# A change to a kernel

A Trainium2 kernel in Tile for eight cores. Each change is traced through the code before it is run; then its result is given, and at the end why.

## The inputs

From the reference program:

~~~python
kernel_name = 'mk_flamingo_gated_d1_seqx_r8_186647'
~~~

The reference program's inputs, by name, type and shape, before any split over the cores:

~~~text
x: bfloat16 [32, 128, 128]
ctx_768: bfloat16 [32, 77, 96]
g_xattn: bfloat16 [1]
g_ffn: bfloat16 [1]
L0_xattn_norm_g: bfloat16 [128]
L0_xattn_norm_b: bfloat16 [128]
L0_xattn_tnorm_g: bfloat16 [96]
L0_xattn_tnorm_b: bfloat16 [96]
L0_xattn_Wq: bfloat16 [128, 128]
L0_xattn_bq: bfloat16 [128]
L0_xattn_Wk: bfloat16 [96, 128]
L0_xattn_bk: bfloat16 [128]
L0_xattn_Wv: bfloat16 [96, 128]
L0_xattn_bv: bfloat16 [128]
L0_ffn_w_router: bfloat16 [128, 8]
L0_ffn_w1: bfloat16 [8, 128, 128]
L0_ffn_w2: bfloat16 [8, 128, 128]
~~~

## The kernel

This version passes the check below.

~~~python
import math
from contextlib import ExitStack
from concourse import mybir
BF = mybir.dt.bfloat16
HF = mybir.dt.float16
F32 = mybir.dt.float32
AF = mybir.ActivationFunctionType
OP = mybir.AluOpType
AX = mybir.AxisListType
ET = mybir.EngineType
EPS = 1e-5
GROUPS = [[0], [1], [2, 3]]
VGROUPS = [[0], [1], [2, 3]]
UPIECES = [(0, 4), (4, 6), (6, 8)]
ORDER = """
hct@H hbq@H iden@G hx1@H msk0@G cen_@D hbv@H msk1@G cen32_@G hw1@H mask_@A htb_@G hx0@H stc.3@D id32@G stc.2@D hnb@H
hg1@G agc.2@D stc.1@D hbk@H stc.0@D hg0@G hwv@H stx.2@D agc.0@D stx.3@D dm.0@P htg_@G hwq@H lnc.0@A agx.3@D agc.3@D
agc.1@D dm.1@P hng@H rsc.0@A stx.1@D lnc.1@A zc_.0@D hwk@H dm.2@P agx.1@D rsc.1@A agx.2@D lnc.2@A hw2@H dm.3@P zc_.1@D
lnx.2@A tc_.0@P rsc.2@A stx.0@D hwr@H rsx.2@A tc_.1@P lnx.1@A dm.4@P zc_.2@G agx.0@D zx_.2@D rsx.1@A pw_.0@P tg0@A
zc_.3@D lnx.0@A tx_.2@P tg1@D dm.5@P cT_.0@D ngf@G rsx.0@A tgf@G w1c_.0@A tc_.2@P tg2@D zx_.0@G tg3@D pv.0@P pc.0@P tg4@D
cT_.1@A zx_.3@D pw_.1@P va.0@A ck.0@D pc.1@P kbd_.0.1@D w1c_.1@A tx_.0@P kbd_.0.2@G tx_.3@P tc_.3@P pv.1@P xT_.0@D dm.6@P
cT_.2@D va.1@A dm.7@P wr32_@G px.0@P xT_.2@A ck.1@D kbd_.0.3@G pc.2@P kbd_.1.1@D xk.0@A kbd_.1.2@D px.3@P ck.2@A
kbd_.1.3@G kbd_.0.0@D S1.0.2@P zx_.1@D xk.3@A S1.0.0@P mx.0.2@D tx_.1@P kbd_.2.2@G pwr@P mx.0.0@D xT_.1@A pv.2@P S1.0.3@P
kbd_.3.1@D kbd_.3.3@G va.2@A px.1@P mx.0.3@D wrc_@A S1.3.1@P S1.0.1@P xk.1@D kbd_.1.0@G nT.0.1@P S1.3.3@P mx.0.1@D
ne.0.1@A S1.1.3@P mx.3.3@D kbd_.2.1@G S2.0.2@P nT.0.0@P mx.1.3@D S1.1.1@P S1.1.2@P ne.0.0@A S2.0.3@P kbd_.2.0@G ex.0.2@A
mx.1.1@D S2.0.0@P mx.1.2@D ex.0.3@A S2.0.1@P kbd_.3.2@G PV.0.2@P mx.3.1@D ex.0.0@A nT.1.1@P PV.0.3@P S1.1.0@P ne.1.1@D
kbd_.3.0@G px.2@P ex.0.1@A kbd_.2.3@D mx.1.0@D S2.1.3@P xk.2@A S1.3.2@P PV.0.0@P ex.1.3@A nT.1.0@P mx.3.2@D S1.3.0@P
S1.2.0@P ne.1.0@A S2.1.2@P mx.3.0@D PV.1.3@P nT.3.1@P PV.0.1@P mx.2.0@D ex.1.2@A S2.1.1@P nT.3.0@P rec.0@D dm.8@P
ex.1.1@A S1.2.2@P x1m.0@D PV.1.2@P S1.2.3@P x1a.0@D ne.3.1@A S2.1.0@P mx.2.2@D tr.0@P PV.1.1@P ex.1.0@A bn.0@D S2.3.2@P
mx.2.3@D S1.2.1@P S2.3.3@P ex.3.2@A ne.3.0@D PV.1.0@P z32.0@D nT.2.1@P ex.3.3@A S2.3.0@P ne.2.1@D z2T.0@G pl.0@P ag.0@D
mx.2.1@D ex.3.0@A S2.2.2@P mxl.0@D ph.0.0@P lm.0@D ln2.0@A rec.1@D nT.2.0@P PV.3.2@P ex.2.2@A S2.3.1@P x1m.1@D PV.3.3@P
ne.2.0@D ph.0.1@P ex.3.1@A x1a.1@G PV.2.2@P S2.2.0@P re2.0@A tr.1@P bn.1@D ex.2.0@A PV.3.1@P S2.2.3@P z32.1@D PV.3.0@P
ag.1@D exx.0@A ph.0.2@P z2T.1@G pl.1@P rec.3@D ln2.1@A me.0@D p1a.0@G S2.2.1@P ex.2.3@A mxl.1@D PV.2.0@P u.0.1@D ex.2.1@A
lm.1@D ph.1.0@P p1r.0@D x1m.3@D ph.1.1@P re2.1@A p1b.0@G u.0.0@D PV.2.1@P PV.2.3@P exx.1@A ph.1.2@P u.0.2@A x1a.3@G
me.1@D rec.2@D pu.0.0@P p1a.1@G u.1.2@A x1m.2@D tr.3@P bn.3@D pu.0.1@P x1a.2@D z32.3@A sq.0.0@A bn.2@D z2T.3@G pl.3@P
p1r.1@D ag.2@D tr.2@P ag.3@D sq.0.1@A p1b.1@G mxl.3@D w2_.0.0@P lm.3@D u.1.1@D ph.3.1@P z32.2@A ln2.3@A w2_.0.1@P u.1.0@D
z2T.2@G re2.3@A pu.1.1@P exx.3@A ph.2.2@P ob_.0@D pl.2@P ln2.2@A p1a.3@G ph.3.0@P me.3@D re2.2@A mxl.2@D bc.0@G pu.1.0@P
u.3.1@A lm.2@D p1r.3@D ph.2.0@P u.3.0@D p1b.3@G ph.3.2@P exx.2@A ph.2.1@P sq.1.0@A u.3.2@D p1a.2@G pu.3.0@P sq.1.1@A
me.2@D w2_.1.0@P u.2.1@D pu.3.1@P sq.3.0@A u.2.2@D w2_.1.1@P u.2.0@D sq.3.1@A pu.2.1@P w2_.3.0@P ob_.1@D sq.2.1@A
pu.2.0@P p1r.2@D w2_.3.1@P p1b.2@G sq.2.0@A ob_.3@D bc.1@G w2_.2.0@P bc.3@G w2_.2.1@P ob_.2@D bc.2@G
""".split()
def input_shard_spec():
    c = ("core_a", "core_b", "hbm")
    return {"x": (c, None, None), "ctx_768": (c, None, None)}
def kernel(tc, ins, outs):
    nc = tc.nc
    x, ctx = ins["x"], ins["ctx_768"]
    out = outs[0]
    NB, T, D = 4, 128, 128
    N, L, H, E = 77, 96, 16, 8
    scale = 1.0 / 8.0 ** 0.5
    eng = {"D": nc.vector, "G": nc.gpsimd, "A": nc.scalar, "H": nc.sync}
    with (
        ExitStack() as ctxs,
        tc.sbuf_pool(name="const", bufs=1) as cp,
        tc.psum_pool(name="ps", bufs=8) as pp,
    ):
        nc.scalar.preload_act_table_set("natural_log_exp_and_others")
        ob = [cp.tile([T, D], BF, name=f"ob{b}") for b in range(NB)]
        every = [cp.tile([64, 8, 2 * D], BF, name=f"every{i}") for i in range(NB)]
        cc = ctxs.enter_context(tc.collective(replica_groups=[list(range(8))], shared_outs=[e[:] for e in every], sems=NB))
        ctxs.enter_context(tc.manual_schedule(engines={ET.PE, ET.DVE, ET.Activation, ET.Pool, ET.SP}))
        xt = [cp.tile([T, D], BF, name="xt0"), cp.tile([T, NB - 1, D], BF, name="xt1")]
        xb = lambda b: xt[0][:] if b == 0 else xt[1][:, b - 1, :]
        ct = cp.tile([N, NB, L], BF, name="ct")
        wq = cp.tile([D, 2, 128], BF, name="wq")
        wk = cp.tile([L + 1, 2, 128], BF, name="wk")
        wv = cp.tile([L + 1, D], BF, name="wv")
        wr = cp.tile([D, E], BF, name="wr")
        w1 = cp.tile([D, E, D], BF, name="w1")
        w2 = cp.tile([D, E, D], BF, name="w2")
        tgb = cp.tile([L, 2], BF, name="tgb")
        ngb = cp.tile([D, 2], BF, name="ngb")
        bq = cp.tile([D, 2, 128], BF, name="bq")
        ones = cp.tile([D, T], HF, name="ones")
        gx = cp.tile([128, 2], BF, name="gx")
        col = lambda k: ins[k].rearrange("(p o) -> p o", o=1)
        row = lambda k: ins[k].rearrange("(o d) -> o d", o=1)
        LOADS = {
            "hct": (ct[:], ctx.rearrange("b n l -> n b l")),
            "hx0": (xt[0][:], x[0]),
            "hx1": (xt[1][:], x[1:NB].rearrange("b t d -> t b d")),
            "hwk": (wk[:L, :, 0:64], ins["L0_xattn_Wk"].rearrange("l (a k) -> l a k", a=2)),
            "hbk": (wk[L:L + 1, :, 0:64], ins["L0_xattn_bk"].rearrange("(o a k) -> o a k", o=1, a=2)),
            "hwq": (wq[:, :, 0:64], ins["L0_xattn_Wq"].rearrange("l (a k) -> l a k", a=2)),
            "hbq": (bq[0:1, :, 0:64], ins["L0_xattn_bq"].rearrange("(o a k) -> o a k", o=1, a=2)),
            "hng": (ngb[:, 0:1], col("L0_xattn_norm_g")),
            "hnb": (ngb[:, 1:2], col("L0_xattn_norm_b")),
            "htg_": (tgb[:, 0:1], col("L0_xattn_tnorm_g")),
            "htb_": (tgb[:, 1:2], col("L0_xattn_tnorm_b")),
            "hwv": (wv[:L, :], ins["L0_xattn_Wv"][:, :]),
            "hbv": (wv[L:L + 1, :], row("L0_xattn_bv")),
            "hwr": (wr[:], ins["L0_ffn_w_router"][:, :]),
            "hw1": (w1[:], ins["L0_ffn_w1"].rearrange("e c d -> c e d")),
            "hw2": (w2[:], ins["L0_ffn_w2"].rearrange("e d c -> d e c")),
            "hg0": (gx[:, 0:1], row("g_xattn").to_broadcast([128, 1])),
            "hg1": (gx[:, 1:2], row("g_ffn").to_broadcast([128, 1])),
        }
        warm = cp.tile([128, 512], HF, name="warm")
        ident = cp.tile([128, 128], HF, name="ident")
        msk = cp.tile([D, 8], HF, name="msk")
        epst = cp.tile([128, 4], F32, name="epst")
        cT = [cp.tile([L + 1, len(g), N], HF, name=f"cT{i}") for i, g in enumerate(GROUPS)]
        vaug = [cp.tile([N, len(g), H, 9], HF, name=f"vaug{i}") for i, g in enumerate(VGROUPS)]
        nm = [[cp.tile([T, 72], HF, name=f"nm{i}{a}") for a in range(2)] for i in range(2)]
        nc.vector.memset(wk[:, :, 64:128], 0.0)
        nc.vector.memset(wk[L:L + 1, :, 64:72], 1.0)
        nc.vector.memset(wq[:, :, 64:128], 0.0)
        nc.vector.memset(bq[:], 0.0)
        nc.vector.memset(ones[:], 1.0)
        nc.vector.memset(ident[:], 1.0)
        nc.vector.memset(msk[:], 1.0)
        nc.vector.memset(warm[:], 0.0)
        nc.vector.memset(epst[:, 0:1], EPS)
        nc.vector.memset(epst[:, 1:2], EPS * EPS)
        nc.vector.memset(epst[:, 2:3], -math.log(2.0))
        for t in cT:
            nc.vector.memset(t[L:L + 1], 1.0)
        for t in vaug:
            nc.vector.memset(t[:, :, :, 8], 1.0)
        for t in nm[0] + nm[1]:
            nc.vector.memset(t[:, 0:64], 0.0)
        def psum(shape, dt, name):
            return pp.tile(shape, dt, name=name, tag="g")
        pw = psum([128, 512], F32, "pw")
        for i in range(7):
            nc.tensor.matmul(pw[:], lhsT=warm[:, 0:128], rhs=warm[:], start=True, stop=True)
        zc = cp.tile([N, NB, L], HF, name="zc")
        zx = cp.tile([T, NB, D], HF, name="zx")
        kT = [cp.tile([D, 2, len(g), N], HF, name=f"kT{i}") for i, g in enumerate(GROUPS)]
        xT = [cp.tile([D, len(g), T], HF, name=f"xT{i}") for i, g in enumerate(GROUPS)]
        q2 = [cp.tile([D, 2, T], HF, name=f"q2{b}") for b in range(NB)]
        mask = cp.tile([D, 8, N], HF, name="mask")
        kbd = [[cp.tile([D, 4, N], HF, name=f"kbd{b}{p}") for p in range(4)] for b in range(NB)]
        gof = {b: (g, i) for g, bs in enumerate(GROUPS) for i, b in enumerate(bs)}
        vof = {b: (g, i) for g, bs in enumerate(VGROUPS) for i, b in enumerate(bs)}
        tg = cp.tile([128, 2], F32, name="tg")
        wr32 = cp.tile([D, E], F32, name="wr32")
        wrc = cp.tile([D, E], F32, name="wrc")
        w1c = [cp.tile([D, 4, D], HF, name=f"w1c{j}") for j in range(2)]
        cen = cp.tile([128, 128], HF, name="cen")
        cen32 = cp.tile([128, 128], F32, name="cen32")
        ident32 = cp.tile([128, 128], F32, name="ident32")
        W = {}
        def sb(key, shape, dt):
            if key not in W:
                W[key] = cp.tile(shape, dt, name="_".join(str(k) for k in key))
            return W[key]
        def pt(key, shape, dt):
            if key not in W:
                W[key] = psum(shape, dt, "_".join(str(k) for k in key))
            return W[key]
        def copy(e, dst, src):
            if e == "A":
                nc.scalar.activation(out=dst, in_=src, func=AF.Identity)
            else:
                eng[e].tensor_copy(out=dst, in_=src)
        OPS = {}
        def op(f):
            OPS[f.__name__] = f
            return f
        @op
        def dm(e, k): nc.tensor.matmul(pw[:], lhsT=warm[:, 0:128], rhs=warm[:], start=True, stop=True)
        @op
        def iden(e):
            nc.gpsimd.affine_select(out=ident[:], in_=ident[:], pattern=[[-1, 128]], base=0,
                                    channel_multiplier=1, compare_op=OP.is_equal, fill=0.0)
        @op
        def msk0(e):
            nc.gpsimd.affine_select(out=msk[0:64], in_=msk[0:64], pattern=[[-8, 8]], base=0,
                                    channel_multiplier=1, compare_op=OP.is_ge, fill=0.0)
            nc.gpsimd.affine_select(out=msk[64:128], in_=msk[64:128], pattern=[[-1, 8]], base=0,
                                    channel_multiplier=1, compare_op=OP.is_equal, fill=0.0)
        @op
        def msk1(e):
            nc.gpsimd.affine_select(out=msk[0:64], in_=msk[0:64], pattern=[[8, 8]], base=7,
                                    channel_multiplier=-1, compare_op=OP.is_ge, fill=0.0)
        @op
        def mask_(e): copy(e, mask[:], msk.rearrange("d (h o) -> d h o", o=1).to_broadcast([D, 8, N]))
        def bst(key, src, np_): nc.vector.bn_stats(out=sb(("st",) + key, [np_, 6], F32)[:], in_=src)
        def bag(key, mv, np_): nc.vector.bn_aggr(out=mv, in_=W[("st",) + key][:])
        def mvt(k, g): return sb(("mv", k, g), [N if k == "c" else T, len(GROUPS[g]), 2], F32)
        def rt(k, g): return sb(("r", k, g), [N if k == "c" else T, len(GROUPS[g])], F32)
        def znorm(e, k, b):
            g, i = gof[b]
            src, dst = (ct[:, b, :], zc[:, b, :]) if k == "c" else (xb(b), zx[:, b, :])
            eng[e].tensor_scalar(out=dst, in0=src, scalar1=mvt(k, g)[:, i, 0:1], scalar2=rt(k, g)[:, i:i + 1],
                                 op0=OP.subtract, op1=OP.mult)
        tgb32 = cp.tile([L, 2], F32, name="tgb32")
        ngb32 = cp.tile([D, 2], F32, name="ngb32")
        @op
        def tgf(e): nc.gpsimd.tensor_copy(out=tgb32[:], in_=tgb[:])
        @op
        def ngf(e): nc.gpsimd.tensor_copy(out=ngb32[:], in_=ngb[:])
        def affine(e, dst, src, v):
            if e == "A":
                v = tgb32 if v is tgb else ngb32
                nc.scalar.activation(out=dst, in_=src, func=AF.Identity, scale=v[:, 0:1], bias=v[:, 1:2])
            else:
                nc.vector.tensor_scalar(out=dst, in0=src, scalar1=v[:, 0:1], scalar2=v[:, 1:2], op0=OP.mult, op1=OP.add)
        @op
        def stc(e, b): bst(("c", b), ct[:, b, :], N)
        @op
        def stx(e, b): bst(("x", b), xb(b), T)
        @op
        def agc(e, b): bag(("c", b), mvt("c", gof[b][0])[:, gof[b][1], :], N)
        @op
        def agx(e, b): bag(("x", b), mvt("x", gof[b][0])[:, gof[b][1], :], T)
        @op
        def lnc(e, g): nc.scalar.activation(out=rt("c", g)[:], in_=mvt("c", g)[:, :, 1], func=AF.Ln, bias=epst[:N, 0:1])
        @op
        def rsc(e, g): nc.scalar.activation(out=rt("c", g)[:], in_=rt("c", g)[:], func=AF.Exp, scale=-0.5)
        @op
        def lnx(e, g): nc.scalar.activation(out=rt("x", g)[:], in_=mvt("x", g)[:, :, 1], func=AF.Ln, scale=1.0 + EPS, bias=epst[:T, 1:2])
        @op
        def rsx(e, g): nc.scalar.activation(out=rt("x", g)[:], in_=rt("x", g)[:], func=AF.Exp, scale=-0.5)
        @op
        def zc_(e, b): znorm(e, "c", b)
        @op
        def zx_(e, b): znorm(e, "x", b)
        @op
        def tc_(e, b):
            g, i = gof[b]
            nc.tensor.transpose(out=pt(("ptc", g), [L, len(GROUPS[g]), N + 1], HF)[:, i, 0:N], in_=zc[:, b, :], identity=ident[:N, :N])
        @op
        def tx_(e, b):
            g, i = gof[b]
            nc.tensor.transpose(out=pt(("ptx", g), [D, len(GROUPS[g]), T], HF)[:, i, :], in_=zx[:, b, :], identity=ident[:])
        @op
        def cT_(e, g): affine(e, cT[g][:L], W[("ptc", g)][:, :, 0:N], tgb)
        @op
        def xT_(e, g): affine(e, xT[g][:], W[("ptx", g)][:], ngb)
        @op
        def pc(e, g):
            p = pt(("pk", g), [D, 2, len(GROUPS[g]), N], F32)
            for a in range(2):
                nc.tensor.matmul(p[:, a], lhsT=wk[:, a, :], rhs=cT[g][:], start=True, stop=True)
        @op
        def px(e, b):
            g, i = gof[b]
            p = pt(("pq", b), [D, 2, T], F32)
            for a in range(2):
                nc.tensor.matmul(p[:, a], lhsT=wq[:, a, :], rhs=xT[g][:, i, :], start=True, stop=False)
                nc.tensor.matmul(p[:, a], lhsT=bq[:, a, :], rhs=ones[:], start=False, stop=True)
        @op
        def ck(e, g): copy(e, kT[g][:], W[("pk", g)][:])
        @op
        def xk(e, b): copy(e, q2[b][:], W[("pq", b)][:])
        @op
        def kbd_(e, b, p):
            g, k = gof[b]
            a, h0 = p // 2, 4 * (p % 2)
            eng[e].tensor_tensor(out=kbd[b][p][:], in0=kT[g][:, a, k, :].rearrange("d (o n) -> d o n", o=1).to_broadcast([D, 4, N]),
                                 in1=mask[:, h0:h0 + 4, :], op=OP.mult)
        @op
        def pv(e, v):
            bs = VGROUPS[v]
            p = pt(("pv", v), [N, len(bs), D], F32)
            for i, b in enumerate(bs):
                g, k = gof[b]
                nc.tensor.matmul(p[:, i, :], lhsT=cT[g][:, k, :], rhs=wv[:], start=True, stop=True)
        @op
        def va(e, v):
            nc.scalar.activation(out=vaug[v][:, :, :, 0:8], in_=W[("pv", v)].rearrange("n b (h d) -> n b h d", d=8), func=AF.Identity,
                                 scale=tg[:N, 0:1])
        @op
        def tg0(e): nc.scalar.activation(out=tg[:], in_=gx[:], func=AF.Exp, scale=2.0)
        @op
        def tg1(e): nc.vector.tensor_scalar(out=tg[:], in0=tg[:], scalar1=1.0, scalar2=None, op0=OP.add)
        @op
        def tg2(e): nc.vector.reciprocal(out=tg[:], in_=tg[:])
        @op
        def tg3(e): nc.vector.tensor_scalar(out=tg[:], in0=tg[:], scalar1=-2.0, scalar2=1.0, op0=OP.mult, op1=OP.add)
        @op
        def tg4(e): nc.vector.tensor_scalar(out=tg[:, 1:2], in0=tg[:, 1:2], scalar1=4.0, scalar2=None, op0=OP.mult)
        @op
        def cen_(e): nc.vector.tensor_scalar(out=cen[:], in0=ident[:], scalar1=-1.0 / 128, scalar2=None, op0=OP.add)
        @op
        def cen32_(e): nc.gpsimd.tensor_copy(out=cen32[:], in_=cen[:])
        @op
        def id32(e): nc.gpsimd.tensor_copy(out=ident32[:], in_=ident[:])
        @op
        def wr32_(e): nc.gpsimd.tensor_copy(out=wr32[:], in_=wr[:])
        @op
        def pw_(e, j): nc.tensor.matmul(pt(("pw1", j), [D, 4, D], F32)[:], lhsT=cen[:], rhs=w1[:, 4 * j:4 * j + 4, :], start=True, stop=True)
        @op
        def w1c_(e, j): copy(e, w1c[j][:], W[("pw1", j)][:])
        @op
        def pwr(e): nc.tensor.matmul(pt(("pwr", 0), [D, E], F32)[:], lhsT=cen32[:], rhs=wr32[:], start=True, stop=True)
        @op
        def wrc_(e): copy(e, wrc[:], W[("pwr", 0)][:])
        @op
        def S1(e, b, p): nc.tensor.matmul(pt(("s1", b, p), [T, 4, N], F32)[:], lhsT=q2[b][:, p // 2, :], rhs=kbd[b][p][:], start=True, stop=True)
        @op
        def mx(e, b, p):
            c = 64 + 4 * (p % 2)
            nc.vector.tensor_reduce(out=nm[b % 2][p // 2][:, c:c + 4], in_=W[("s1", b, p)][:], axis=AX.X, op=OP.max, negate=True)
        @op
        def nT(e, b, a): nc.tensor.matmul(pt(("nT", b, a), [72, T], F32)[:], lhsT=nm[b % 2][a][:], rhs=ident[:], start=True, stop=True)
        @op
        def ne(e, b, a): copy(e, q2[b][64:72, a, :], W[("nT", b, a)][64:72, :])
        @op
        def S2(e, b, q):
            s2 = pt(("s2", b, q), [N, 4, T], F32)
            for j in range(4):
                nc.tensor.matmul(s2[:, j, :], lhsT=kbd[b][q][:, j, :], rhs=q2[b][:, q // 2, :], start=True, stop=True)
        @op
        def ex(e, b, q): nc.scalar.activation(out=sb(("eT", b % 2, q), [N, 4, T], HF)[:], in_=W[("s2", b, q)][:], func=AF.Exp, scale=scale)
        @op
        def PV(e, b, q):
            v, k = vof[b]
            py = pt(("py", b), [T, H, 9], F32)
            for j in range(4):
                nc.tensor.matmul(py[:, 4 * q + j, :], lhsT=W[("eT", b % 2, q)][:, j, :], rhs=vaug[v][:, k, 4 * q + j, :], start=True, stop=True)
        @op
        def rec(e, b): nc.vector.reciprocal(out=sb(("rec", b), [T, H], F32)[:], in_=W[("py", b)][:, :, 8])
        @op
        def x1m(e, b):
            nc.vector.tensor_tensor(out=sb(("x1", b), [T, D], F32).rearrange("t (h d) -> t h d", d=8), in0=W[("py", b)][:, :, 0:8],
                                    in1=W[("rec", b)].rearrange("t (h o) -> t h o", o=1).to_broadcast([T, H, 8]), op=OP.mult)
        @op
        def x1a(e, b): eng[e].tensor_tensor(out=W[("x1", b)][:], in0=W[("x1", b)][:], in1=xb(b), op=OP.add)
        @op
        def tr(e, b): nc.tensor.transpose(out=pt(("pz", b), [T, 144], F32)[:, 0:128], in_=W[("x1", b)][:], identity=ident32[:])
        @op
        def bn(e, b): bst(("2", b), W[("x1", b)][:], T)
        @op
        def ag(e, b): bag(("2", b), sb(("mv2", b), [T, 2], F32)[:], T)
        @op
        def ln2(e, b): nc.scalar.activation(out=sb(("r2", b), [T, 1], F32)[:], in_=W[("mv2", b)][:, 1:2], func=AF.Ln, bias=epst[:, 0:1])
        @op
        def re2(e, b): nc.scalar.activation(out=W[("r2", b)][:], in_=W[("r2", b)][:], func=AF.Exp, scale=-0.5, bias=epst[:, 2:3])
        @op
        def z32(e, b): copy(e, sb(("z32", b), [D, T], F32)[:], W[("pz", b)][:, 0:128])
        @op
        def z2T(e, b): copy(e, sb(("z2T", b), [D, T], HF)[:], W[("z32", b)][:])
        @op
        def pl(e, b): nc.tensor.matmul(W[("pz", b)][:, 128:136], lhsT=W[("z32", b)][:], rhs=wrc[:], start=True, stop=True)
        @op
        def mxl(e, b): nc.vector.max(out=W[("pz", b)][:, 136:144], in_=W[("pz", b)][:, 128:136])
        @op
        def lm(e, b):
            pz = W[("pz", b)]
            nc.vector.tensor_scalar(out=sb(("lm", b), [T, 16], F32)[:], in0=pz[:, 128:144], scalar1=pz[:, 136:137], scalar2=None, op0=OP.subtract)
        @op
        def exx(e, b): nc.scalar.activation(out=sb(("ex", b), [T, 16], F32)[:], in_=W[("lm", b)][:], func=AF.Exp, scale=W[("r2", b)][:, 0:1])
        @op
        def me(e, b):
            l = W[("lm", b)]
            nc.vector.scalar_tensor_tensor(out=sb(("me", b), [T, E], F32)[:], in0=l[:, 0:8], scalar=l[:, 9:10],
                                           in1=W[("ex", b)][:, 0:8], op0=OP.is_ge, op1=OP.mult)
        @op
        def p1a(e, b):
            t = W[("ex", b)]
            nc.gpsimd.tensor_scalar(out=sb(("p1", b), [T, 1], F32)[:], in0=t[:, 9:10], scalar1=t[:, 9:10], scalar2=1.0, op0=OP.mult, op1=OP.add)
        @op
        def p1r(e, b): nc.vector.reciprocal(out=W[("p1", b)][:], in_=W[("p1", b)][:])
        @op
        def p1b(e, b):
            p1, r2 = W[("p1", b)], W[("r2", b)]
            nc.gpsimd.tensor_scalar(out=p1[:], in0=p1[:], scalar1=r2[:, 0:1], scalar2=r2[:, 0:1], op0=OP.mult, op1=OP.mult)
            nc.gpsimd.tensor_tensor(out=p1[:], in0=p1[:], in1=tg[:, 1:2], op=OP.mult)
        @op
        def ph(e, b, j):
            e0, e1 = UPIECES[j]
            nc.tensor.matmul(pt(("ph", b, j), [T, e1 - e0, D], F32)[:], lhsT=W[("z2T", b)][:], rhs=w1c[e0 // 4][:, e0 % 4:e0 % 4 + e1 - e0, :],
                             start=True, stop=True)
        @op
        def u(e, b, j):
            e0, e1 = UPIECES[j]
            n = e1 - e0
            t, ph_, m_ = sb(("u", b % 2, j), [T, n, D], HF), W[("ph", b, j)], W[("me", b)]
            if e == "A":
                for k in range(n):
                    nc.scalar.activation(out=t[:, k, :], in_=ph_[:, k, :], func=AF.Relu, scale=m_[:, e0 + k:e0 + k + 1])
            else:
                nc.vector.scalar_tensor_tensor(out=t[:], in0=ph_[:], scalar=0.0,
                                               in1=m_[:, e0:e1].rearrange("t (e o) -> t e o", o=1).to_broadcast([T, n, D]),
                                               op0=OP.max, op1=OP.mult)
        @op
        def pu(e, b, j):
            p = pt(("pu", b, j), [D, 4, T], HF)
            for i, (e0, e1) in enumerate(UPIECES):
                for k in range(e0, e1):
                    if k // 4 == j:
                        nc.tensor.transpose(out=p[:, k % 4, :], in_=W[("u", b % 2, i)][:, k - e0, :], identity=ident[:])
        @op
        def sq(e, b, j): nc.scalar.activation(out=sb(("u2", b % 2, j), [D, 4, T], BF)[:], in_=W[("pu", b, j)][:], func=AF.Square)
        @op
        def w2_(e, b, j):
            for k in range(4):
                nc.tensor.matmul(pt(("po", b), [T, D], F32)[:], lhsT=W[("u2", b % 2, j)][:, k, :], rhs=w2[:, 4 * j + k, :],
                                 start=(j == 0 and k == 0), stop=(j == 1 and k == 3))
        @op
        def ob_(e, b):
            nc.vector.scalar_tensor_tensor(out=ob[b][:], in0=W[("po", b)][:], scalar=W[("p1", b)][:, 0:1], in1=W[("x1", b)][:],
                                           op0=OP.mult, op1=OP.add)
        @op
        def bc(e, b):
            cc.remote_dma_broadcast_einops(every[b][:], ob[b][:], remote_sem=cc.sems[b],
                                           repeat="R (a k) c -> S a R (k c)", sizes={"k": 2})
            cc.wait_inc(cc.sems[b], 16, acquire=[every[b][:]])
            nc.sync.dma_start(out=out.rearrange("(r b) (a k) d -> b a r (k d)", b=NB, k=2)[b], in_=every[b][:])
        for item in ORDER:
            name, e = item.split("@")
            name, *idx = name.split(".")
            if name in LOADS:
                dst, src = LOADS[name]
                eng[e].dma_start(out=dst, in_=src)
            else:
                OPS[name](e, *(int(k) for k in idx))
~~~

## The check

Each version is built for the chip and then run in the instruction-level simulator with its race detector on. The run must end, and the outputs must be finite and agree with the reference within bounds. A version can fail by a data race, a semaphore race, a deadlock, NaN or inf, wrong values, a read of memory that it has not written, or a refusal by the build. The simulator fills memory that was never written with NaN and refuses most reads of bytes that still belong to an earlier tile. Tile gives a tile its slot at its first write; tiles of one tag take their slots in the order in which the code first writes them, while other ready work may be reordered; a deadlock over slots is found when the kernel is built.

## Change 1, to the kernel above

~~~diff
--- before.py
+++ after.py
@@ -1,6 +1,7 @@
 import math
 from contextlib import ExitStack
-from concourse import mybir
+from concourse import bass, mybir
+from concourse.replica_groups import get_cc_xor_peer_info
 BF = mybir.dt.bfloat16
 HF = mybir.dt.float16
 F32 = mybir.dt.float32
@@ -13,31 +14,31 @@
 VGROUPS = [[0], [1], [2, 3]]
 UPIECES = [(0, 4), (4, 6), (6, 8)]
 ORDER = """
-hct@H hbq@H iden@G hx1@H msk0@G cen_@D hbv@H msk1@G cen32_@G hw1@H mask_@A htb_@G hx0@H stc.3@D id32@G stc.2@D hnb@H
-hg1@G agc.2@D stc.1@D hbk@H stc.0@D hg0@G hwv@H stx.2@D agc.0@D stx.3@D dm.0@P htg_@G hwq@H lnc.0@A agx.3@D agc.3@D
-agc.1@D dm.1@P hng@H rsc.0@A stx.1@D lnc.1@A zc_.0@D hwk@H dm.2@P agx.1@D rsc.1@A agx.2@D lnc.2@A hw2@H dm.3@P zc_.1@D
-lnx.2@A tc_.0@P rsc.2@A stx.0@D hwr@H rsx.2@A tc_.1@P lnx.1@A dm.4@P zc_.2@G agx.0@D zx_.2@D rsx.1@A pw_.0@P tg0@A
-zc_.3@D lnx.0@A tx_.2@P tg1@D dm.5@P cT_.0@D ngf@G rsx.0@A tgf@G w1c_.0@A tc_.2@P tg2@D zx_.0@G tg3@D pv.0@P pc.0@P tg4@D
-cT_.1@A zx_.3@D pw_.1@P va.0@A ck.0@D pc.1@P kbd_.0.1@D w1c_.1@A tx_.0@P kbd_.0.2@G tx_.3@P tc_.3@P pv.1@P xT_.0@D dm.6@P
-cT_.2@D va.1@A dm.7@P wr32_@G px.0@P xT_.2@A ck.1@D kbd_.0.3@G pc.2@P kbd_.1.1@D xk.0@A kbd_.1.2@D px.3@P ck.2@A
-kbd_.1.3@G kbd_.0.0@D S1.0.2@P zx_.1@D xk.3@A S1.0.0@P mx.0.2@D tx_.1@P kbd_.2.2@G pwr@P mx.0.0@D xT_.1@A pv.2@P S1.0.3@P
-kbd_.3.1@D kbd_.3.3@G va.2@A px.1@P mx.0.3@D wrc_@A S1.3.1@P S1.0.1@P xk.1@D kbd_.1.0@G nT.0.1@P S1.3.3@P mx.0.1@D
-ne.0.1@A S1.1.3@P mx.3.3@D kbd_.2.1@G S2.0.2@P nT.0.0@P mx.1.3@D S1.1.1@P S1.1.2@P ne.0.0@A S2.0.3@P kbd_.2.0@G ex.0.2@A
-mx.1.1@D S2.0.0@P mx.1.2@D ex.0.3@A S2.0.1@P kbd_.3.2@G PV.0.2@P mx.3.1@D ex.0.0@A nT.1.1@P PV.0.3@P S1.1.0@P ne.1.1@D
-kbd_.3.0@G px.2@P ex.0.1@A kbd_.2.3@D mx.1.0@D S2.1.3@P xk.2@A S1.3.2@P PV.0.0@P ex.1.3@A nT.1.0@P mx.3.2@D S1.3.0@P
-S1.2.0@P ne.1.0@A S2.1.2@P mx.3.0@D PV.1.3@P nT.3.1@P PV.0.1@P mx.2.0@D ex.1.2@A S2.1.1@P nT.3.0@P rec.0@D dm.8@P
-ex.1.1@A S1.2.2@P x1m.0@D PV.1.2@P S1.2.3@P x1a.0@D ne.3.1@A S2.1.0@P mx.2.2@D tr.0@P PV.1.1@P ex.1.0@A bn.0@D S2.3.2@P
-mx.2.3@D S1.2.1@P S2.3.3@P ex.3.2@A ne.3.0@D PV.1.0@P z32.0@D nT.2.1@P ex.3.3@A S2.3.0@P ne.2.1@D z2T.0@G pl.0@P ag.0@D
-mx.2.1@D ex.3.0@A S2.2.2@P mxl.0@D ph.0.0@P lm.0@D ln2.0@A rec.1@D nT.2.0@P PV.3.2@P ex.2.2@A S2.3.1@P x1m.1@D PV.3.3@P
-ne.2.0@D ph.0.1@P ex.3.1@A x1a.1@G PV.2.2@P S2.2.0@P re2.0@A tr.1@P bn.1@D ex.2.0@A PV.3.1@P S2.2.3@P z32.1@D PV.3.0@P
-ag.1@D exx.0@A ph.0.2@P z2T.1@G pl.1@P rec.3@D ln2.1@A me.0@D p1a.0@G S2.2.1@P ex.2.3@A mxl.1@D PV.2.0@P u.0.1@D ex.2.1@A
-lm.1@D ph.1.0@P p1r.0@D x1m.3@D ph.1.1@P re2.1@A p1b.0@G u.0.0@D PV.2.1@P PV.2.3@P exx.1@A ph.1.2@P u.0.2@A x1a.3@G
-me.1@D rec.2@D pu.0.0@P p1a.1@G u.1.2@A x1m.2@D tr.3@P bn.3@D pu.0.1@P x1a.2@D z32.3@A sq.0.0@A bn.2@D z2T.3@G pl.3@P
-p1r.1@D ag.2@D tr.2@P ag.3@D sq.0.1@A p1b.1@G mxl.3@D w2_.0.0@P lm.3@D u.1.1@D ph.3.1@P z32.2@A ln2.3@A w2_.0.1@P u.1.0@D
-z2T.2@G re2.3@A pu.1.1@P exx.3@A ph.2.2@P ob_.0@D pl.2@P ln2.2@A p1a.3@G ph.3.0@P me.3@D re2.2@A mxl.2@D bc.0@G pu.1.0@P
-u.3.1@A lm.2@D p1r.3@D ph.2.0@P u.3.0@D p1b.3@G ph.3.2@P exx.2@A ph.2.1@P sq.1.0@A u.3.2@D p1a.2@G pu.3.0@P sq.1.1@A
-me.2@D w2_.1.0@P u.2.1@D pu.3.1@P sq.3.0@A u.2.2@D w2_.1.1@P u.2.0@D sq.3.1@A pu.2.1@P w2_.3.0@P ob_.1@D sq.2.1@A
-pu.2.0@P p1r.2@D w2_.3.1@P p1b.2@G sq.2.0@A ob_.3@D bc.1@G w2_.2.0@P bc.3@G w2_.2.1@P ob_.2@D bc.2@G
+hct@H hbq@H iden@G hx1@H msk0@G cen_@D msk1@G cen32_@G hbv@H mask_@A htb_@G hw1@H stc.3@D id32@G stc.1@D hx0@H hg1@G
+stc.2@D agc.2@D stc.0@D htg_@G agc.0@D hnb@H agc.3@D agc.1@D lnc.0@A dm.0@P hg0@G hbk@H stx.2@D lnc.1@A stx.3@D rsc.1@A
+dm.1@P hwv@H rsc.0@A agx.3@D lnc.2@A stx.1@D zc_.1@G hwq@H dm.2@P rsc.2@A agx.1@D zc_.0@D hng@H lnx.1@A zc_.3@D dm.3@P
+zc_.2@D rsx.1@A hwk@H tc_.1@P tc_.3@P agx.2@D zx_.1@G tc_.2@P hw2@H lnx.2@A tc_.0@P stx.0@D dm.4@P agx.0@D hwr@H cT_.0@D
+pw_.0@P tg0@A rsx.2@A tgf@G lnx.0@A tg1@D zx_.2@D pv.0@P rsx.0@A dm.5@P cT_.1@A ngf@G tg2@D tg3@D tx_.2@P cT_.2@A pw_.1@P
+tg4@D zx_.3@D w1c_.0@A pc.0@P zx_.0@D pc.2@P ck.0@D va.0@A tx_.0@P tx_.1@P kbd_.0.1@D ck.2@A kbd_.0.3@G pv.2@P xT_.0@D
+pc.1@P xT_.1@A tx_.3@P kbd_.2.2@D pv.1@P px.0@P xT_.2@A ck.1@D wr32_@G px.1@P kbd_.3.3@G kbd_.1.2@D xk.0@A pwr@P xk.1@D
+va.1@A px.3@P kbd_.1.3@G va.2@A S1.0.3@P kbd_.1.1@D S1.1.2@P kbd_.3.1@D xk.3@A S1.1.1@P mx.1.2@D w1c_.1@A S1.0.1@P
+kbd_.1.0@G S1.1.3@P mx.1.1@D dm.6@P dm.7@P kbd_.2.0@G mx.1.3@D S1.3.1@P S1.3.3@P S1.1.0@P mx.3.1@D nT.1.1@P dm.8@P
+kbd_.2.1@G mx.3.3@D ne.1.1@A px.2@P mx.1.0@D S2.1.3@P kbd_.0.2@G S2.1.2@P xk.2@D ex.1.3@A nT.1.0@P mx.0.1@D kbd_.3.2@G
+ne.1.0@A S1.0.2@P mx.0.3@D ex.1.2@A PV.1.3@P S1.2.0@P mx.0.2@D S2.1.1@P kbd_.3.0@G S1.3.2@P mx.2.0@D S1.2.2@P ex.1.1@A
+nT.0.1@P PV.1.2@P S2.1.0@P mx.2.2@D ne.0.1@A S1.3.0@P kbd_.0.0@D PV.1.1@P ex.1.0@A S2.0.2@P mx.3.0@D S2.0.3@P ex.0.2@A
+kbd_.2.3@D PV.1.0@P nT.3.0@P mx.3.2@D S1.0.0@P S1.2.3@P ne.3.0@A ex.0.3@A PV.0.2@P mx.0.0@D S2.3.0@P mx.2.3@D nT.3.1@P
+nT.0.0@P ex.3.0@A S2.3.1@P ne.0.0@D nT.2.1@P PV.0.3@P wrc_@D ex.3.1@A ne.2.1@D S2.0.0@P rec.1@D S2.2.2@P x1m.1@D ex.0.0@A
+PV.3.1@P S2.0.1@P x1a.1@D ex.2.2@A bn.1@D PV.0.0@P tr.1@P ag.1@D S2.2.3@P ex.0.1@A z32.1@D PV.2.2@P PV.3.0@P S1.2.1@P
+ln2.1@A z2T.1@G ex.2.3@A PV.0.1@P mx.2.1@D pl.1@P ph.1.0@P re2.1@A mxl.1@D ne.3.1@A PV.2.3@P lm.1@D nT.2.0@P ph.1.1@P
+rec.0@D S2.3.2@P exx.1@A x1m.0@D ph.1.2@P me.1@D ex.3.2@A x1a.0@G S2.3.3@P ne.2.0@D u.1.1@D p1a.1@G S2.2.0@P ex.3.3@A
+bn.0@D PV.3.2@P tr.0@P p1r.1@D ag.0@D S2.2.1@P ex.2.0@A u.1.0@D p1b.1@G PV.3.3@P ex.2.1@A rec.3@D pu.1.0@P x1m.3@D
+ln2.0@A z32.0@A PV.2.1@P x1a.3@D PV.2.0@P sq.1.0@A bn.3@D z2T.0@G pl.0@P rec.2@D tr.3@P u.1.2@A ph.0.0@P x1m.2@D mxl.0@D
+ph.0.1@P z32.3@A w2_.1.0@P lm.0@D x1a.2@G ag.3@D re2.0@A pu.1.1@P z2T.3@G exx.0@A pl.3@P ln2.3@A bn.2@D p1a.0@G me.0@D
+ph.3.1@P re2.3@A ph.3.0@P mxl.3@D u.0.1@D sq.1.1@A ph.3.2@P ag.2@D p1r.0@D lm.3@D ph.0.2@P u.0.0@D ln2.2@A w2_.1.1@P
+p1b.0@G re2.2@A tr.2@P exx.3@A u.0.2@A z32.2@D pu.0.0@P p1a.3@G ob_.1@D pl.2@P z2T.2@G me.3@D sq.0.0@A p1r.3@D bc.1@G
+u.3.2@D ph.2.2@P p1b.3@G pu.0.1@P mxl.2@D u.3.1@A lm.2@D w2_.0.0@P u.3.0@D ph.2.0@P exx.2@A sq.0.1@A ph.2.1@P pu.3.1@P
+me.2@D p1a.2@G u.2.1@D pu.3.0@P u.2.2@A w2_.0.1@P u.2.0@D sq.3.0@A pu.2.1@P ob_.0@D sq.3.1@A pu.2.0@P p1r.2@D bc.0@G
+w2_.3.0@P sq.2.0@A p1b.2@G w2_.3.1@P sq.2.1@A ob_.3@D w2_.2.0@P bc.3@G w2_.2.1@P ob_.2@D bc.2@G
 """.split()
 def input_shard_spec():
     c = ("core_a", "core_b", "hbm")
@@ -78,8 +79,6 @@
         row = lambda k: ins[k].rearrange("(o d) -> o d", o=1)
         LOADS = {
             "hct": (ct[:], ctx.rearrange("b n l -> n b l")),
-            "hx0": (xt[0][:], x[0]),
-            "hx1": (xt[1][:], x[1:NB].rearrange("b t d -> t b d")),
             "hwk": (wk[:L, :, 0:64], ins["L0_xattn_Wk"].rearrange("l (a k) -> l a k", a=2)),
             "hbk": (wk[L:L + 1, :, 0:64], ins["L0_xattn_bk"].rearrange("(o a k) -> o a k", o=1, a=2)),
             "hwq": (wq[:, :, 0:64], ins["L0_xattn_Wq"].rearrange("l (a k) -> l a k", a=2)),
@@ -96,13 +95,14 @@
             "hg0": (gx[:, 0:1], row("g_xattn").to_broadcast([128, 1])),
             "hg1": (gx[:, 1:2], row("g_ffn").to_broadcast([128, 1])),
         }
+        halves = {"hx0": (xt[0], x[0].rearrange("(a k) d -> k a d", k=2)), "hx1": (xt[1], x[1:NB].rearrange("b (a k) d -> k a b d", k=2))}
         warm = cp.tile([128, 512], HF, name="warm")
         ident = cp.tile([128, 128], HF, name="ident")
         msk = cp.tile([D, 8], HF, name="msk")
         epst = cp.tile([128, 4], F32, name="epst")
         cT = [cp.tile([L + 1, len(g), N], HF, name=f"cT{i}") for i, g in enumerate(GROUPS)]
         vaug = [cp.tile([N, len(g), H, 9], HF, name=f"vaug{i}") for i, g in enumerate(VGROUPS)]
-        nm = [[cp.tile([T, 72], HF, name=f"nm{i}{a}") for a in range(2)] for i in range(2)]
+        nm = [[cp.tile([T, 72], HF, name=f"nm{i}{a}") for a in range(2)] for i in range(NB)]
         nc.vector.memset(wk[:, :, 64:128], 0.0)
         nc.vector.memset(wk[L:L + 1, :, 64:72], 1.0)
         nc.vector.memset(wq[:, :, 64:128], 0.0)
@@ -118,7 +118,7 @@
             nc.vector.memset(t[L:L + 1], 1.0)
         for t in vaug:
             nc.vector.memset(t[:, :, :, 8], 1.0)
-        for t in nm[0] + nm[1]:
+        for t in sum(nm, []):
             nc.vector.memset(t[:, 0:64], 0.0)
         def psum(shape, dt, name):
             return pp.tile(shape, dt, name=name, tag="g")
@@ -294,9 +294,9 @@
         @op
         def mx(e, b, p):
             c = 64 + 4 * (p % 2)
-            nc.vector.tensor_reduce(out=nm[b % 2][p // 2][:, c:c + 4], in_=W[("s1", b, p)][:], axis=AX.X, op=OP.max, negate=True)
-        @op
-        def nT(e, b, a): nc.tensor.matmul(pt(("nT", b, a), [72, T], F32)[:], lhsT=nm[b % 2][a][:], rhs=ident[:], start=True, stop=True)
+            nc.vector.tensor_reduce(out=nm[b][p // 2][:, c:c + 4], in_=W[("s1", b, p)][:], axis=AX.X, op=OP.max, negate=True)
+        @op
+        def nT(e, b, a): nc.tensor.matmul(pt(("nT", b, a), [72, T], F32)[:], lhsT=nm[b][a][:], rhs=ident[:], start=True, stop=True)
         @op
         def ne(e, b, a): copy(e, q2[b][64:72, a, :], W[("nT", b, a)][64:72, :])
         @op
@@ -305,13 +305,13 @@
             for j in range(4):
                 nc.tensor.matmul(s2[:, j, :], lhsT=kbd[b][q][:, j, :], rhs=q2[b][:, q // 2, :], start=True, stop=True)
         @op
-        def ex(e, b, q): nc.scalar.activation(out=sb(("eT", b % 2, q), [N, 4, T], HF)[:], in_=W[("s2", b, q)][:], func=AF.Exp, scale=scale)
+        def ex(e, b, q): nc.scalar.activation(out=sb(("eT", b, q), [N, 4, T], HF)[:], in_=W[("s2", b, q)][:], func=AF.Exp, scale=scale)
         @op
         def PV(e, b, q):
             v, k = vof[b]
             py = pt(("py", b), [T, H, 9], F32)
             for j in range(4):
-                nc.tensor.matmul(py[:, 4 * q + j, :], lhsT=W[("eT", b % 2, q)][:, j, :], rhs=vaug[v][:, k, 4 * q + j, :], start=True, stop=True)
+                nc.tensor.matmul(py[:, 4 * q + j, :], lhsT=W[("eT", b, q)][:, j, :], rhs=vaug[v][:, k, 4 * q + j, :], start=True, stop=True)
         @op
         def rec(e, b): nc.vector.reciprocal(out=sb(("rec", b), [T, H], F32)[:], in_=W[("py", b)][:, :, 8])
         @op
@@ -369,7 +369,7 @@
         def u(e, b, j):
             e0, e1 = UPIECES[j]
             n = e1 - e0
-            t, ph_, m_ = sb(("u", b % 2, j), [T, n, D], HF), W[("ph", b, j)], W[("me", b)]
+            t, ph_, m_ = sb(("u", b, j), [T, n, D], HF), W[("ph", b, j)], W[("me", b)]
             if e == "A":
                 for k in range(n):
                     nc.scalar.activation(out=t[:, k, :], in_=ph_[:, k, :], func=AF.Relu, scale=m_[:, e0 + k:e0 + k + 1])
@@ -383,13 +383,13 @@
             for i, (e0, e1) in enumerate(UPIECES):
                 for k in range(e0, e1):
                     if k // 4 == j:
-                        nc.tensor.transpose(out=p[:, k % 4, :], in_=W[("u", b % 2, i)][:, k - e0, :], identity=ident[:])
-        @op
-        def sq(e, b, j): nc.scalar.activation(out=sb(("u2", b % 2, j), [D, 4, T], BF)[:], in_=W[("pu", b, j)][:], func=AF.Square)
+                        nc.tensor.transpose(out=p[:, k % 4, :], in_=W[("u", b, i)][:, k - e0, :], identity=ident[:])
+        @op
+        def sq(e, b, j): nc.scalar.activation(out=sb(("u2", b, j), [D, 4, T], BF)[:], in_=W[("pu", b, j)][:], func=AF.Square)
         @op
         def w2_(e, b, j):
             for k in range(4):
-                nc.tensor.matmul(pt(("po", b), [T, D], F32)[:], lhsT=W[("u2", b % 2, j)][:, k, :], rhs=w2[:, 4 * j + k, :],
+                nc.tensor.matmul(pt(("po", b), [T, D], F32)[:], lhsT=W[("u2", b, j)][:, k, :], rhs=w2[:, 4 * j + k, :],
                                  start=(j == 0 and k == 0), stop=(j == 1 and k == 3))
         @op
         def ob_(e, b):
@@ -397,14 +397,24 @@
                                            op0=OP.mult, op1=OP.add)
         @op
         def bc(e, b):
-            cc.remote_dma_broadcast_einops(every[b][:], ob[b][:], remote_sem=cc.sems[b],
-                                           repeat="R (a k) c -> S a R (k c)", sizes={"k": 2})
-            cc.wait_inc(cc.sems[b], 16, acquire=[every[b][:]])
+            for arm in tc.SwitchCoreId([ET.Pool], n=256):
+                r = arm.logical % 8
+                peers = [get_cc_xor_peer_info(arm.logical - r + k, k, node_id_4=arm.node_id_4) for k in range(8)]
+                to = peers[r]
+                moves = [([bass.Src(ob[b][64 * k:64 * k + 64, :])],
+                          [bass.Dst(every[b][:, r, k * D:k * D + D], rid=to.peer_routing_id, pnc=to.peer_pid, write_sem=cc.sems[b].sem)])
+                         for k in range(2)]
+                cc.remote_dma_fused([bass.RemoteDMATransfer(dma_engine_mask=to.peer_dma_mask, pieces=moves)])
+                if r == 0:
+                    cc.wait_inc(cc.sems[b], sum(bin(p.peer_dma_mask).count("1") for p in peers), acquire=[every[b][:]])
             nc.sync.dma_start(out=out.rearrange("(r b) (a k) d -> b a r (k d)", b=NB, k=2)[b], in_=every[b][:])
         for item in ORDER:
             name, e = item.split("@")
             name, *idx = name.split(".")
-            if name in LOADS:
+            if name in halves:
+                for k in range(2):
+                    eng[e].dma_start(out=halves[name][0][64 * k:64 * k + 64], in_=halves[name][1][k])
+            elif name in LOADS:
                 dst, src = LOADS[name]
                 eng[e].dma_start(out=dst, in_=src)
             else:
~~~

### Trace

1. The hunks in order.
   - Imports: `bass` and `get_cc_xor_peer_info`.
   - `ORDER`: replaced whole. It sets the first-write order of the PSUM tag `g`, which has 8 slots.
   - `LOADS` loses `hx0` and `hx1`. `halves` loads `xt[0]` and `xt[1]` in two DMAs each, with a row permutation.
   - `nm`: from 2 to 4 pairs, with the memset loop over `sum(nm, [])`. `mx` and `nT` index `nm[b]`.
   - `eT`, `u`, `u2`: key `b % 2` becomes `b` in `ex`, `PV`, `u`, `pu`, `sq` and `w2_`.
   - `bc`: the broadcast becomes a per-core switch with one fused remote DMA, and a wait only where `r == 0`.
   - The item loop gains a `halves` branch.

2. Row permutation. `x[0].rearrange("(a k) d -> k a d", k=2)` puts token 2a+k at partition 64k+a. Partition 0 holds token 0, partition 37 token 74, partition 64 token 1, partition 127 token 127. Does anything mix token rows? Attention takes context keys, not x rows. `bn_stats` is per partition. The transposes carry rows to columns and the later matmuls carry them back, so `ob[b]` keeps the permutation. `bc` sends `ob[b][64 * k:64 * k + 64]` to `every[b][:, r, k * D:k * D + D]`, so row a, half k is token 2a+k. The output side reads `(a k) d -> b a r (k d)`, again 2a+k. The two ends match. For `hx1` the source `[k]` is [64,3,128] and the destination `xt[1][64k:64k+64]` is [64,3,128].

3. Renamed buffers. `ex` creates `("eT", b, q)` and `PV` reads that key. `u` creates `("u", b, j)` and `pu` reads `("u", b, i)`. `sq` and `w2_` share `("u2", b, j)`. `nm[b][a]` for b=2,3 has columns 0:64 zeroed by the new loop, and `mx` fills 64:72. Growth per partition: eT 8 × 1 KiB, u and u2 about 4 × 1 KiB per pair of batches each, nm 4 × 144 B. That is under 20 KiB against a few tens in use.

4. Producers before consumers in the new `ORDER`.
   - `agc.0` and `agc.1` precede `lnc.0` and `lnc.1`; `agc.2` and `agc.3` precede `lnc.2`; `rsc.2` precedes `zc_.3` and `zc_.2`; `tgf` precedes `cT_.1@A`; `tg3` precedes `va.0`.
   - All sixteen `kbd_` items occur, each before its S1; the late ones are `kbd_.0.0` before `S1.0.0` and `kbd_.2.3` before `S1.2.3`.
   - Each `nT` follows both its `mx`: `nT.1.1` after `mx.1.2` and `mx.1.3`, `nT.2.0` after `mx.2.0` and `mx.2.1`. Each `ne` precedes its S2, for example `ne.3.1` before `S2.3.2`.
   - `rec.1` follows PV.1.3, 1.2, 1.1 and 1.0. `wrc_` precedes `pl.1`. `p1r.b` lies between `p1a.b` and `p1b.b` each time. `ob_.0` follows `w2_.0.1` and `p1b.0`.

5. Could `ne` overwrite `q2` rows 64:72 before an S1 reads them? `ne.b.a` reads `nT.b.a`, which needs both `mx`, each of which reads its S1. The data chain orders it.

6. Engine legality of moved operations. Items newly on G, such as `zc_.1`, `zx_.1`, `x1a.0` and `x1a.2`, have SBUF operands only. PSUM readers such as `cT_`, `xT_`, `ck`, `xk`, `ne`, `z32`, `wrc_` and `w1c_` are all on A or D. The Trainium skill's PSUM page bars GpSimd and DMA there. `cT_.2@A` takes `tgb32`, written by `tgf` earlier.

7. PSUM slots: is a ninth tile ever needed before a release listed earlier?
   - After `tc_.0`: pw, ptc1, ptc2, ptc0 = 4. After `pc.2`: pw, ptx2, pw1.1, pv0, pk0, pk2 = 6.
   - After `px.0`: pw, ptx2, pw1.1, pv2, pk1, pv1, pq0 = 7; `xT_.2` and `ck.1` follow.
   - After `S1.1.0`: pw, pwr, s1.0.3, s1.0.1, s1.3.1, s1.3.3, s1.1.0 = 7. `mx.3.1` then frees one, `nT.1.1` makes 7 again, and `dm.8` ends pw.
   - Middle, at `S1.2.1`: nT.3.1, py0, py3, pz1, s2.2.3, py2, s1.2.1 = 7. `ex.2.3` and `mx.2.1` bring 5.
   - At `ph.1.2`: py3, py2, ph.1.0, nT.2.0, ph.1.1, s2.3.2, ph.1.2 = 7; `ex.3.2` frees one, `S2.3.3` makes 7, and `ne.2.0` and `u.1.1` free two.
   - At `ph.3.0`: pz3, ph.0.0, ph.0.1, po1, pu.1.1, ph.3.1, ph.3.0 = 7. The tail, at `pu.3.1`, is about 5.
   The count never passes 8, so every slot wait points backwards in the list.

8. Accumulation groups sharing a bank: `py` issues `start=True` per head on disjoint columns, in new orders such as PV.3.1 first. The Trainium skill's PSUM page says the flag clears bits, not data, and each slice is a single matmul, so no partial sum is lost. `w2_.b.0` still precedes `w2_.b.1`, so `po` starts with j=0.

9. Destination of `bc`. For r=5, `peers[5]` is built from core base+5 with xor 5, which is base+0. For r=0 it is core 0 itself; for r=7, 7 xor 7 = 0. So all eight cores write rank 0's `every[b][:, r]`, on disjoint columns r·256 to r·256+255, with two halves covering all 64 partitions.

10. Count. Rank 0 waits for the sum of popcounts of all eight senders' masks, and each sender uses that same `peer_dma_mask`. If each engine in a mask posts one increment, the sum equals what arrives, and a mask of two engines gives the old constant 16. Each b has its own semaphore, so batches cannot fill each other's wait. `ob[b]` is written once and never reused, so a late send reads stable bytes.

11. Does the final DMA on ranks 1 to 7 read unwritten bytes? `nc.sync.dma_start(out=..., in_=every[b][:])` stands outside the arm, and there `every[b]` is filled by nobody, so those cores copy fill bytes to their own `out`. Whether the comparison takes every core's `out` or only rank 0's is not in the printed lines. The gather is built with a wait at rank 0 only, which fits a result taken from rank 0. On rank 0 the DMA follows the wait through `acquire=[every[b][:]]`.

12. Weighing. Layout, buffers, slots and counts close. The riskiest new access is the store of `every[b]`: on rank 0 `cc.wait_inc(... acquire=[every[b][:]])` closes it. On the other ranks it is NaN, and would surface as NaN in an output if those cores were compared. The forecast is a pass, with that as the main doubt.

Verdict before the run: it passes the check (chance of passing: 68 in 100).

### Result

The version read memory that it had not written, or went out of bounds.

~~~text
concourse.bass_interp.WorkerFailure: Worker process crashed during simulation: 4 (exit code 1), 7 (exit code 1)
Worker 4 raised RuntimeError: Attempt to read data for sbuf tensor every1_106 (id: 11) accessed memory that's uninitialized
(The other workers' errors are in this exception's `raised`, and on stderr.)
~~~

## Trying a fix

Step 11 found it: on workers 4 and 7, `every[b]` has no writer, and `every1_106` is the destination of `bc.1`, the first `bc` in `ORDER`. The repair must confine the store to the `r == 0` arm, issued by Pool, the only engine that `SwitchCoreId` names.

~~~diff
--- before.py
+++ after.py
@@ -408,5 +408,5 @@
                 if r == 0:
                     cc.wait_inc(cc.sems[b], sum(bin(p.peer_dma_mask).count("1") for p in peers), acquire=[every[b][:]])
-            nc.sync.dma_start(out=out.rearrange("(r b) (a k) d -> b a r (k d)", b=NB, k=2)[b], in_=every[b][:])
+                    nc.gpsimd.dma_start(out=out.rearrange("(r b) (a k) d -> b a r (k d)", b=NB, k=2)[b], in_=every[b][:])
         for item in ORDER:
             name, e = item.split("@")
~~~

Ranks 1 to 7 no longer read `every[b]`, and on rank 0 the store waits for that arm's count. Pool on rank 0 now stands at each store until all senders of that batch arrive; no other core's send waits for a store of rank 0, so no cycle forms. The main doubt is whether the check also compares `out` of the other cores, which is now never written. The mask counts are also untested so far. Chance of passing: 72 in 100.

The patched version passed the check.

The run confirms that confining the store to rank 0 removes the refused read, and that unwritten `out` on the other cores does not fail this check; it was not run on a chip. The patch cures the fault. "must confine the store to the `r == 0` arm, issued by Pool" is too strong: naming `ET.SP` in the switch as well would let `nc.sync` issue it there. Rank 0's later Pool items now queue behind each store's wait.

## Why change 1 failed

The deciding rule, that a read of unwritten memory is refused on any core, comes from the check and the message. `wait_inc` as called here declares a count and itself executes nothing, and the join pads the slot on arms that announced less, so on ranks 1 to 7 the store after the join is released with no data landed. Before the change, the broadcast filled `every[b]` on every core, and each declared its count.

On a chip (not run) ranks 1 to 7 would store whatever bytes their SBUF held. Whether that spoils the result depends on whether their `out` counts or is the same memory as rank 0's, which is not printed.

The trace in hindsight. Step 11 found the fault and then let it go. It asks whether the `out` of ranks 1 to 7 is compared, but the check lists "a read of memory that it has not written" as a failure in itself, and the read happens on those cores whatever is compared. Its claim that those cores "copy fill bytes" to `out` is false in the simulator, which refuses the read, so no copy is made.

Step 12 repeats the slip by naming NaN in a compared output as the way the fault would surface. The refusal comes at the read, before any comparison.

Step 10's count is not at fault: the patched version leaves it as it was and passes.

To carry over. When a broadcast to all cores becomes a send to one, check every later read of the receive buffer on each core: a read left outside the receiving rank's arm touches bytes that were never written there, even if that core's output is ignored.
